# A change to a kernel

A Trainium2 kernel in raw Bass. Each change is traced through the code before it is run; then its result is given, and at the end why.

## The inputs

From the reference program:

~~~python
kernel_name = 'mk_metaformer_d1_conv_nhwc256_391ef7'
~~~

The reference program's inputs, by name, type and shape:

~~~text
x: float32 [4, 64, 64, 256]
L0_ffn_W_gat: float32 [256, 16]
L0_ffn_att_src: float32 [4, 4]
L0_ffn_att_dst: float32 [4, 4]
L0_ffn_b_gat: float32 [16]
L0_ffn_ln_gamma: float32 [16]
L0_ffn_ln_beta: float32 [16]
L0_ffn_W1: float32 [4, 256, 512]
L0_ffn_b1: float32 [4, 512]
L0_ffn_W2: float32 [4, 512, 256]
L0_ffn_b2: float32 [4, 256]
L0_ffn_edge_index: int32 [2, 1048576]
~~~

## The kernel

This version passes the check below. Parts that the changes do not touch are left out, as marked.

~~~python
import numpy as np
import concourse.bass as bass
from concourse import mybir
F32 = mybir.dt.float32
BF16 = mybir.dt.bfloat16
I32 = mybir.dt.int32
ALU = mybir.AluOpType
ACT = mybir.ActivationFunctionType
AX = mybir.AxisListType
P = 128
IMAGES, SIDE, D = 4, 64, 256
M = SIDE * SIDE
TOKENS = IMAGES * M
TILES = TOKENS // P
PAIRS = TILES // 2
PAIRS_OF_IMAGE = M // P // 2
DC = D // P
BANK = 512
CORR_CHUNKS = M // BANK
EXPERTS, HEADS, HID = 4, 4, 512
HC = HID // P
GAT = HEADS * EXPERTS
TAB = HEADS + GAT + HEADS
LN_C_EPS, LN_T_EPS, LN_G_EPS = 1e-6, 1e-5, 1e-5
EDGES = 1048576
ECOLS = EDGES // P
ECHUNK = 512
EQ = 4
CHUNK = EQ * P
MAX_CHUNKS = EDGES // CHUNK + TILES
CHUNK_COLS = (MAX_CHUNKS + 8 + P - 1) // P
# ... lines 32 to 35 left out
MASKED = -1.0e30
SUPER = P
GROUPS = SUPER // 4
# ... lines 39 to 46 stand in the diff
C_BEFORE = C_WINDOW + 2 * P - 1
C_PICK = C_BEFORE + 3 * GROUPS
C_LIFT = C_PICK + GROUPS
C_ALL = C_LIFT + 1
C_NET = C_ALL
WIRES = P
# ... lines 53 to 67 left out
    for at in range(0, WIRES, 2 * p):
# ... lines 69 to 74 left out
TICKS = len(GROUP_STAGES) + 1
# ... lines 76 to 95 left out
def shape_constants():
    c = np.zeros((P, C_TOTAL), np.float32)
    r = np.arange(P)
# ... lines 99 to 105 stand in the diff
    c[:, C_BEFORE:C_BEFORE + 3 * GROUPS] = r[:, None] < 4 * (np.arange(3 * GROUPS) % GROUPS)[None, :]
    g = r[:3 * GROUPS]
# ... lines 108 to 145 left out
class Tally:
    def __init__(self, engine, sem, base=0):
        self.engine, self.sem, self.base, self.n = engine, sem, base, 0
    def mark(self, instruction):
        self.n += 1
        return instruction.then_inc(self.sem, 1)
    def wait(self):
        self.engine.wait_ge(self.sem, self.base + self.n)
    def then(self, instruction):
        self.mark(instruction)
        self.wait()
class Buffers:
    pass
def build(nc, x, w_gat, att_src, att_dst, b_gat, ln_gamma, ln_beta, w1, b1, w2, b2, edges, consts, out):
    sb = nc.alloc_sbuf_tensor
    sem = nc.alloc_semaphore
    def scratch(name, shape, dt=F32):
        return nc.dram_tensor(name, shape, dt, kind="Internal").ap()
    settled = [sem(f"settled_{e}") for e in ("vector", "gpsimd", "sync", "tensor")]
    xnt_d = scratch("xnt_d", [P, DC, TOKENS])
    hk_d = scratch("hk_d", [P, DC, TOKENS])
    x2_d = scratch("x2_d", [TILES, P, D])
    y_d = scratch("y_d", [TILES, P, EXPERTS * D])
    table_d = scratch("table_d", [TOKENS, TAB])
# ... lines 170 to 172 left out
    chunk_tile_d = scratch("chunk_tile_d", [CHUNK_COLS, P], I32)
    loops_d = scratch("loops_d", [1, 2], I32)
# ... lines 175 to 184 stand in the diff
    cst = sb("cst", [P, C_ALL], F32)
    net = sb("net", [P, TICKS, WIRES], F32)
# ... lines 187 to 193 stand in the diff
    psum = nc.alloc_psum_tensor("psum", [P, 8, BANK], F32)
    ident = cst[:, C_IDENT:C_IDENT + P]
    ones = cst[:, C_ONES:C_ONES + P]
    iota = cst[:, C_IOTA:C_IOTA + P]
    def carve(first, shape, dt=F32):
        n = int(np.prod(shape))
        width = n if dt in (F32, I32) else n // 2
        v = arena[:, first:first + width]
        if dt is not F32:
            v = v.bitcast(dt)
        if len(shape) == 2:
            return v.rearrange("p (a b) -> p a b", a=shape[0])
        if len(shape) == 3:
            return v.rearrange("p (a b c) -> p a b c", a=shape[0], b=shape[1])
        return v
    b = Buffers()
    b.arena, b.att_dst, b.att_src, b.b1, b.b1s, b.b2 = (
        arena, att_dst, att_src, b1, b1s, b2)
    b.b2s, b.b_gat, b.carve, b.chunk_tile_d, b.consts, b.counts = (
        b2s, b_gat, carve, chunk_tile_d, consts, counts)
    b.cst, b.edges, b.eps, b.gat, b.gathered_d, b.ident = (
        cst, edges, eps, gat, gathered_d, ident)
    b.iota, b.iota_bf, b.ln_beta, b.ln_gamma, b.loops_d, b.ones = (
        iota, iota_bf, ln_beta, ln_gamma, loops_d, ones)
    b.ones_bf, b.order_bf, b.out_t, b.place_d, b.psum, b.rank_bf = (
        ones_bf, order_bf, out_t, place_d, psum, rank_bf)
    b.sb, b.sem, b.settled, b.sorted_d, b.table_d, b.w1 = (
        sb, sem, settled, sorted_d, table_d, w1)
    b.w1s, b.w2, b.w2s, b.w_gat, b.words_d, b.wtab = (
# ... lines 223 to 229 stand in the diff
    segment_max(nc, b)
# ... lines 231 to 233 left out
def prepare(nc, b):
    sem, carve, psum = b.sem, b.carve, b.psum
    const_in, weight_in = sem("const_in"), sem("weight_in")
    consts_cast = sem("consts_cast")
# ... lines 238 to 243 left out
    xt_out = [sem(f"xt_out{s}") for s in range(2)]
# ... lines 245 to 252 stand in the diff
    hi4 = carve(at + 3072, [ECHUNK], I32)
# ... lines 254 to 259 stand in the diff
    xn = [carve(at + 8704 + 1024 * s, [4, D]) for s in range(2)]
    xt = [b.xnt[:, :, s * 512:s * 512 + 512] for s in range(2)]
# ... lines 262 to 277 left out
    with nc.Block() as block:
        @block.sync
        def _(sp):
            sp.dma_start(b.cst[:], b.consts[:, 0:C_ALL]).then_inc(const_in, 16)
            sp.dma_start(b.net[:].rearrange("p t w -> p (t w)"), b.consts[:, C_NET:]).then_inc(const_in, 16)
            for n, v in enumerate((b.att_src.rearrange("h e -> (h e)"), b.att_dst.rearrange("h e -> (h e)"), b.b_gat,
                                   b.ln_gamma, b.ln_beta)):
                sp.dma_start(b.gat[:, n, :], v.rearrange("(o k) -> o k", o=1).broadcast_to([P, GAT])).then_inc(
# ... lines 286 to 288 left out
            with sp.Fori(0, N_E) as i:
                for s in range(2):
                    sp.wait_ge(edges_read, (i * 2 + s) if s == 0 else i * 2)
                    col = (i * 2 + s) * ECHUNK
# ... lines 293 to 300 stand in the diff
            for s in range(2):
                sp.dma_start(xs[s], x_q[s]).then_inc(x_in[s], 16)
            with sp.Fori(0, N_X) as i:
                for s in range(2):
                    sp.wait_ge(turned_copied, i * 2 + s + 1)
                    tok = (i * 2 + s) * 512
                    sp.dma_start(b.xnt_d[:, :, bass.ds(tok, 512)], xt[s]).then_inc(xt_out[s], 16)
                    sp.dma_start(b.hk_d[:, :, bass.ds(tok, 512)], ht[s]).then_inc(xt_out[s], 16)
# ... lines 309 to 315 stand in the diff
                sp.wait_ge(x_in[s], 16 * (N_X + 1))
        @block.vector
        def _(dve):
            t = Tally(dve, dve_step)
            nc.vector.memset(b.eps[:, 0:1], LN_C_EPS)
            nc.vector.memset(b.eps[:, 1:2], LN_T_EPS)
# ... lines 322 to 340 stand in the diff
                    t = Tally(dve, dve_step, base=k * STEPS + base)
# ... lines 342 to 354 stand in the diff
                        cols = slice(u * 64, u * 64 + 64)
                        nc.vector.tensor_tensor(hot16[h], hi4[:, cols].unsqueeze(2).broadcast_to([P, 64, 16]),
                                                b.iota[:, 0:16].unsqueeze(1).broadcast_to([P, 64, 16]), ALU.is_equal)
                        nc.vector.tensor_tensor(hot8[h], lo3[:, cols].unsqueeze(2).broadcast_to([P, 64, 8]),
                                                     b.iota[:, 0:8].unsqueeze(1).broadcast_to([P, 64, 8]),
                                                     ALU.is_equal).then_inc(hot_ready, 1)
                    dve.wait_ge(hot_used, (k + 1) * SUBS)
                    dve.wait_ge(edges_read, k)
                    nc.vector.tensor_tensor(b.counts[:], b.counts[:], psum[:, 0, 0:64], ALU.add).then_inc(
# ... lines 364 to 366 left out
            with dve.Fori(0, N_X) as i:
                for s in range(2):
# ... lines 369 to 374 left out
                    dve.sem_inc(b.settled[0], 1)
# ... lines 376 to 378 left out
                    nc.vector.tensor_scalar(var, mv[:, s, :, 1], LN_C_EPS, None, ALU.add).then_inc(stats_ready, 1)
# ... lines 380 to 414 left out
        def _(act):
# ... lines 416 to 419 left out
            with act.Fori(0, N_E) as i:
                for s in range(2):
                    k = i * 2 + s
                    act.wait_ge(words_made, k + 1)
                    act.dma_start(b.words_d[:, bass.ds(k * ECHUNK, ECHUNK)], words[:, s, :]).then_inc(word_out[s], 16)
            with act.Fori(0, N_X) as i:
                for s in range(2):
# ... lines 427 to 431 left out
                    for c in range(DC):
                        nc.scalar.activation(xt[s][:, c, :], psum[:, xt_bank[s][c], :], ACT.Copy)
                        last = nc.scalar.activation(ht[s][:, c, :], psum[:, ht_bank[s][c], :], ACT.Copy)
# ... lines 435 to 447 stand in the diff
    digits = carve(at + 3392, [2, P], BF16)
# ... lines 449 to 457 left out
    loops_i = carve(at + 3018, [2], I32)
# ... lines 459 to 470 stand in the diff
    place_made, small_made = sem("place_made"), sem("small_made")
    hot_ready, count_ready, count_copied, base_sum_ready, carry_sum_ready, carry_ready = (
        sem("rank_hot_ready"), sem("count_ready"), sem("count_copied"), sem("base_sum_ready"),
# ... lines 474 to 483 stand in the diff
                                    b.cst[:, C_FOLD:C_FOLD + 16].unsqueeze(2).broadcast_to([P, 16, 8]),
                                    ALU.mult).then_inc(fold_ready, 1)
# ... lines 486 to 491 left out
            nc.vector.tensor_scalar(carry[:, 0, :], starts, float(CHUNK), None, ALU.mult).then_inc(base_ready, 1)
# ... lines 493 to 498 left out
            t.then(nc.vector.tensor_tensor(before, ends.unsqueeze(1).broadcast_to([P, CHUNK_COLS, P]),
                                           b.cst[:, C_CID:C_CID + CHUNK_COLS].unsqueeze(2).broadcast_to(
                                               [P, CHUNK_COLS, P]), ALU.is_le))
            t.then(nc.vector.tensor_reduce(tile_f, before, AX.X, ALU.add))
# ... lines 503 to 513 stand in the diff
                    dve.wait_ge(base_sum_ready, k + 1)
                    t = Tally(dve, digit_step, base=k * 5)
                    t.then(nc.vector.tensor_copy(base_i[0:3 * GROUPS, :], psum[0:3 * GROUPS, 6, 0:P]))
                    for d in range(3):
                        r = slice(d * GROUPS, (d + 1) * GROUPS)
                        t.then(nc.vector.tensor_scalar(digit_i[r, :], base_i[r, :], 8 * d, 255,
                                                       ALU.logical_shift_right, ALU.bitwise_and))
# ... lines 521 to 530 stand in the diff
                t.then(nc.vector.tensor_scalar(over, v, BIG, 2.0 * BIG, ALU.is_lt, ALU.mult))
                if n >= 2:
                    dve.wait_ge(place_out[n % 2], 16)
# ... lines 534 to 539 stand in the diff
            nc.tensor.matmul(psum[:, 0, 0:P], b.ones, spread.rearrange("p a c -> p (a c)"), start=True,
                             stop=True).then_inc(totals_ready, 1)
            pe.wait_ge(base_ready, 1)
            def count(slot, g, bank):
                for j in range(4 * g, 4 * g + 4):
# ... lines 545 to 550 stand in the diff
                nc.tensor.matmul(psum[0:3 * GROUPS, 6, 0:P], lies_before, count_bf, start=True, stop=False)
                nc.tensor.matmul(psum[0:3 * GROUPS, 6, 0:P], b.ones[0:1, 0:3 * GROUPS], carry[0:1, s, :], start=False,
# ... lines 553 to 556 left out
            def ranks(k, s, first):
                bases(k, s)
                pe.wait_ge(digit_step, (k + 1) * 5)
                for g in range(GROUPS):
                    hs = hot[s][:, 4 * g:4 * g + 4, :]
                    out = psum[:, g % 4, :]
                    if not first or g >= 4:
                        pe.wait_ge(rank_used, k * GROUPS + (g - 3) if g >= 3 else k * GROUPS - (3 - g))
# ... lines 565 to 567 left out
                    for q in range(3):
                        nc.tensor.matmul(out[:, (q + 1) * P:], b.ones_bf[:],
# ... lines 570 to 596 stand in the diff
            with nc.allow_non_contiguous_dma("a few words"):
                sp.dma_start(b.chunk_tile_d.rearrange("q p -> p q"), tile_i).then_inc(small_out, 16)
            sp.dma_start(b.loops_d[:, :], loops_i[0:1, :]).then_inc(small_out, 16)
            for n in range(4):
                sp.wait_ge(place_made, n + 1)
                sp.dma_start(b.place_d[:, n * quarter:(n + 1) * quarter], place_i[:, n % 2, :]).then_inc(
# ... lines 603 to 606 left out
def pool_rows(nc, b):
    sem, carve, psum, sb = b.sem, b.carve, b.psum, b.sb
# ... lines 609 to 624 left out
    var = sb("var", [P, 2], F32)
    rs = sb("rs", [P, 2], F32)
# ... lines 627 to 633 stand in the diff
    carried = [sem(f"carried{g}") for g in range(2)]
    picked, resid_in, x2_ready, x2_out = sem("picked"), sem("resid_in"), sem("x2_ready"), sem("x2_out")
# ... lines 636 to 650 left out
    STEPS = 8
# ... lines 652 to 657 left out
        at = [min(PER_PAIR * n // FRONT_STEPS, PER_PAIR) for n in (step, step + 1)]
        return [divmod(n, TICKS) for n in range(*at)]
    with nc.Block() as block:
        @block.sync
        def _(sp):
            def load_rows(i):
                sp.dma_start(rows[:], b.xnt_d[:, :, bass.ds(i * (2 * P), 2 * P)]).then_inc(rows_in, 16)
# ... lines 665 to 677 left out
                sp.wait_ge(tn_ready, i + 1)
                sp.dma_start(x2[:], of(x_p, nxt)).then_inc(resid_in, 16)
# ... lines 680 to 685 stand in the diff
            for image in range(1, IMAGES + 1):
                first = PAIRS_OF_IMAGE * (image - 1) - 3 + (image > 1)
# ... lines 688 to 691 left out
                if image < IMAGES:
# ... lines 693 to 695 left out
                    sp.dma_start(b.xnt[:], b.hk_d[:, :, image * M:(image + 1) * M]).then_inc(hk_in, 16)
# ... lines 697 to 704 left out
        def _(pe):
            def front(i, j, t):
                if j == 0 and t == 0:
                    pe.wait_ge(hk_in, (i // PAIRS_OF_IMAGE + 1) * 16)
                    pe.wait_ge(rows_in, (i + 1) * 16)
                for s in range(SLOTS):
                    before = j * TICKS + t
# ... lines 712 to 716 left out
                    flat = z[s][:].rearrange("p n q -> p (n q)")
# ... lines 718 to 748 left out
            def table(i):
# ... lines 750 to 766 left out
            def down(i, e):
                pe.wait_ge(gelu_ready, (i * EXPERTS + (e + 1)) * HC)
# ... lines 769 to 792 left out
            for j in range(ROUNDS):
# ... lines 794 to 799 stand in the diff
            period(PAIRS - 1, False, True)
# ... lines 801 to 806 left out
        def _(dve):
            def residual(i):
# ... lines 809 to 816 left out
                dve.sem_inc(b.settled[0], 1)
# ... lines 818 to 859 left out
        def _(act):
            def front(i, j, t):
                for s in range(SLOTS):
                    act.wait_ge(fe_ready[s], i * PER_PAIR + (j * TICKS + t + 1))
                    bank = psum[:, 2 * s:2 * s + 2, :]
                    flat = z[s][:].rearrange("p n q -> p (n q)").rearrange("p (n q) -> p n q", n=2)
                    if t == 0:
                        last = nc.scalar.activation(flat, bank, ACT.Abs, bias=b.cst[:, C_LIFT:C_LIFT + 1],
                                                    scale=1.0 / D)
                    elif t < TICKS - 1:
                        last = nc.scalar.activation(flat, bank, ACT.Abs)
                    else:
# ... lines 872 to 875 left out
                        last = nc.scalar.activation(fresh_v[:, :, at:at + UNIT_GROUPS * WIRES], bank, ACT.Copy,
                                                    bias=-1.0)
# ... lines 878 to 896 left out
            def table(i):
# ... lines 898 to 962 left out
        def _(pool):
            per_sem = SCAT // SCAT_SEMS
            with pool.Fori(0, ECOLS // SCAT // 2) as i:
                for s in range(2):
# ... lines 967 to 973 left out
                    pool.sem_inc(b.settled[1], 1)
# ... lines 975 to 979 left out
            for k in range(SCAT_SEMS):
                pool.wait_ge(scattered[k], ECOLS // SCAT_SEMS * 16)
# ... lines 982 to 987 left out
def segment_max(nc, b):
    sem, carve, psum = b.sem, b.carve, b.psum
    table = carve(0, [TILES, TAB])
    top = carve(TILES * TAB, [TILES, HEADS])
    at = TILES * (TAB + HEADS)
# ... lines 993 to 998 left out
    best = [carve(at + 16 * s + 12, [HEADS]) for s in range(2)]
# ... lines 1000 to 1005 stand in the diff
    source_ready, spread_ready, turned, best_ready, dve_step = (
        sem("source_ready"), sem("spread_ready"), sem("max_turned"), sem("best_ready"), sem("dve_step_max"))
# ... lines 1008 to 1011 left out
    with nc.Block() as block:
        @block.sync
        def _(sp):
            sp.dma_start(tiles_i[0:1, :], b.chunk_tile_d.rearrange("q p -> (q p)").rearrange("(o k) -> o k", o=1)
# ... lines 1016 to 1024 stand in the diff
                    sp.wait_ge(source_ready, i * 2 + (s + 1))
                    sp.dma_start(word[s], chunk(sorted_c, i * 2 + (s + 2))).then_inc(word_in[s], 16)
# ... lines 1027 to 1031 left out
            for s in range(2):
                sp.wait_ge(word_in[s], (pairs + 1) * 16)
                sp.sem_inc(b.settled[2], 1)
                sp.wait_ge(store_out[s], pairs * 16)
                sp.sem_inc(b.settled[2], 1)
        @block.vector
        def _(dve):
            def take_apart(i, s):
                dve.wait_ge(word_in[s], (i + 1) * 16)
                nc.vector.tensor_scalar(source[s], word[s], 8, None, ALU.logical_shift_right)
                nc.vector.tensor_scalar(low[s], word[s], 255, None, ALU.bitwise_and).then_inc(source_ready, 1)
                dve.wait_ge(source_ready, i * 2 + (s + 1))
                nc.vector.tensor_tensor(other[s], b.iota.unsqueeze(1).broadcast_to([P, EQ, P]),
                                        low[s].unsqueeze(2).broadcast_to([P, EQ, P]),
# ... lines 1046 to 1054 stand in the diff
                for s in range(2):
                    for q in range(EQ):
# ... lines 1057 to 1059 left out
                    nc.vector.tensor_tensor(
                        spread[s], other[s].unsqueeze(1).broadcast_to([P, HEADS, EQ, P]),
                        got[s][:, :, 0:HEADS].rearrange("p q h -> p h q").unsqueeze(3).broadcast_to(
                            [P, HEADS, EQ, P]), ALU.add).then_inc(spread_ready, 1)
                    dve.wait_ge(spread_ready, i * 2 + (s + 1))
                    take_apart(i + 1, s)
                for s in range(2):
# ... lines 1067 to 1070 left out
                    dve.wait_ge(best_ready, i * 4 + (2 * s + 2))
                    t = top[:, bass.ds(tile, 1), :].rearrange("p o h -> p (o h)")
# ... lines 1073 to 1079 stand in the diff
                    pe.wait_ge(spread_ready, i * 2 + (s + 1))
                    pe.wait_ge(best_ready, i * 4 + (2 * s - 2 if s else 0))
                    for h in range(HEADS):
                        for q in range(EQ):
                            last = nc.tensor.transpose(psum[:, 4 * s + h, q * P:(q + 1) * P], spread[s][:, h, q, :],
                                                       b.ident)
# ... lines 1086 to 1092 stand in the diff
                    pool.wait_ge(source_ready, i * 2 + (s + 1))
                    pool.wait_ge(spread_ready, (i * 2 + s) if s == 0 else i * 2)
                    pool.wait_ge(store_out[s], i * 16)
                    pool.sem_inc(b.settled[1], 1)
                    for q in range(EQ):
                        pool.indirect_dma_start(
                            out=got[s][:, q, :], out_offset=None, in_=b.table_d[:, :],
                            in_offset=bass.IndirectOffsetOnAxis(ap=source[s][:, q:q + 1], axis=0),
                            bounds_check=TOKENS - 1, oob_is_err=False).then_inc(got_in[s][q], 16)
def segment_sum(nc, b):
    sem, carve, psum = b.sem, b.carve, b.psum
    W = HEADS + GAT
    table = carve(0, [TILES, TAB])
    top = carve(TILES * TAB, [TILES, HEADS])
    at = TILES * (TAB + HEADS)
    sums = carve(at, [TILES, W])
    info = carve(at + TILES * W, [TILES, 2 * HEADS])
# ... lines 1110 to 1113 left out
    raw = carve(at, [TILES, HEADS])
    at += TILES * HEADS
    R = range(SUM_SLOTS)
# ... lines 1117 to 1123 left out
    at += 80 * SUM_SLOTS
    hot = [carve(at + 512 * s, [EQ, P]) for s in R]
# ... lines 1126 to 1137 stand in the diff
    def chunk(view, c):
        return view[bass.ds(c, 1)].rearrange("o p q -> (o p) q")
    def leaky(dve, t, v):
        t.then(nc.vector.scalar_tensor_tensor(v, v, 0.2, v, ALU.mult, ALU.max))
    with nc.Block() as block:
        @block.sync
        def _(sp):
            sp.dma_start(tiles_i[0:1, :], b.chunk_tile_d.rearrange("q p -> (q p)").rearrange("(o k) -> o k", o=1)
                         ).then_inc(setup_in, 16)
            sp.dma_start(loops_i[0:1, :], b.loops_d[:, :]).then_inc(setup_in, 16)
            sp.wait_ge(setup_in, 32)
# ... lines 1149 to 1155 left out
            for s in R:
                sp.wait_ge(chunk_in[s], rounds * 32)
                sp.sem_inc(b.settled[2], 1)
        @block.vector
        def _(dve):
            t = Tally(dve, info_step)
            t.then(nc.vector.tensor_copy(info[:, :, 0:HEADS], table[:, :, HEADS + GAT:]))
# ... lines 1163 to 1169 stand in the diff
                first = i * N
                for s in R:
                    dve.wait_ge(chunk_in[s], (i + 1) * 32)
                    nc.vector.tensor_scalar(low[s], word[s], 255, None, ALU.bitwise_and).then_inc(low_ready, 1)
                for s in R:
                    dve.wait_ge(low_ready, first + (s + 1))
                    dve.wait_ge(summed, first)
                    nc.vector.tensor_tensor(hot[s], b.iota.unsqueeze(1).broadcast_to([P, EQ, P]),
                                            low[s].unsqueeze(2).broadcast_to([P, EQ, P]),
                                            ALU.is_equal).then_inc(hot_ready, 1)
                for s in R:
                    dve.wait_ge(looked_up, first + (s + 1))
# ... lines 1182 to 1186 left out
                for s in R:
                    dve.wait_ge(exp_ready, first + (s + 1))
                    nc.vector.tensor_tensor(
# ... lines 1190 to 1192 left out
                        ALU.mult).then_inc(value_ready, 1)
                for s in R:
                    dve.wait_ge(summed, first + (s + 1))
# ... lines 1196 to 1200 left out
        def _(pe):
# ... lines 1202 to 1204 left out
            with pe.Fori(0, rounds) as i:
                first = i * N
                for s in R:
                    pe.wait_ge(hot_ready, first + (s + 1))
                    pe.wait_ge(copied, first)
# ... lines 1210 to 1212 left out
                for s in R:
                    pe.wait_ge(copied, first + (s + 1))
                    pe.wait_ge(z_step, first * 3)
                    pe.wait_ge(added, first + 1)
# ... lines 1217 to 1222 left out
                for s in R:
                    pe.wait_ge(value_ready, first + (s + 1))
# ... lines 1225 to 1228 left out
        @block.scalar
# ... lines 1230 to 1235 stand in the diff
                    act.wait_ge(turned, first + (s + 1))
                    act.wait_ge(looked_up, first)
                    nc.scalar.activation(hot_t[s].rearrange("p q e -> p (q e)"), psum[:, s, :], ACT.Copy).then_inc(
                        copied, 1)
                for s in R:
                    act.wait_ge(z_step, (first + (s + 1)) * 3)
                    act.wait_ge(summed, first)
                    nc.scalar.activation(value[s][:, :, 0:HEADS], z[s], ACT.Exp).then_inc(exp_ready, 1)
def route(nc, b):
    sem, carve, psum = b.sem, b.carve, b.psum
    W = HEADS + GAT
    table = carve(0, [TILES, TAB])
    at = TILES * (TAB + HEADS)
    sums = carve(at, [TILES, W])
    info = carve(at + TILES * W, [TILES, 2 * HEADS])
# ... lines 1251 to 1330 left out
    sem, carve = b.sem, b.carve
# ... lines 1332 to 1409 left out
~~~

## The check

Each version is built for the chip and then run in the instruction-level simulator with its race detector on. The run must end, and the outputs must be finite and agree with the reference within bounds. A version can fail by a data race, a semaphore race, a deadlock, NaN or inf, wrong values, a read of memory that it has not written, or a refusal by the build. The simulator fills memory that was never written with NaN and refuses most reads of bytes that still belong to an earlier tile.

## Change 1, to the kernel above

~~~diff
--- before.py
+++ after.py
@@ -39,8 +39,11 @@
 SCAT = 128
 SCAT_SEMS = 8
 SUM_SLOTS = 4
+RING_GROUPS, LAG = 4, 2
+HI_AT = 7 * M + M // 2
+LOW_AT = HI_AT + (ECOLS + SUPER) // 2
 C_IDENT, C_RANK, C_ONES, C_IOTA = 0, P, 2 * P, 3 * P
-C_DIAG = 4 * P
+C_DIAG = 5 * P
 C_FOLD = C_DIAG + 64
 C_CID = C_FOLD + 16
 C_WINDOW = C_CID + CHUNK_COLS
@@ -99,7 +102,7 @@
     c[:, C_IDENT:C_IDENT + P] = np.eye(P)
     c[:, C_RANK:C_RANK + P] = (r[:, None] < r[None, :]) + BIG * np.eye(P)
     c[:, C_ONES:C_ONES + P] = 1.0
-    c[:, C_IOTA:C_IOTA + P] = r[None, :]
+    c[:, C_IOTA:C_IOTA + 2 * P] = np.arange(2 * P)[None, :]
     c[:, C_DIAG:C_DIAG + 64] = (r[:, None] // 16) == (np.arange(64)[None, :] // 8)
     c[:, C_FOLD:C_FOLD + 16] = (r[:, None] % 16) == np.arange(16)[None, :]
     c[:, C_WINDOW + P - 1] = 1.0
@@ -175,10 +178,10 @@
     gathered_d = scratch("gathered_d", [CHUNK_COLS * P, P, EQ * TAB])
     x_t = x.rearrange("b h w d -> (b h w) d").rearrange("(t p) d -> t p d", p=P)
     out_t = out.rearrange("b h w d -> (b h w) d").rearrange("(t p) d -> t p d", p=P)
-    arena = sb("arena", [P, 6 * M], F32)
-    xnt = sb("xnt", [P, DC, M], F32)
-    w1s = sb("w1s", [P, EXPERTS, DC, HID], F32)
-    w2s = sb("w2s", [P, EXPERTS, HC, D], F32)
+    arena = sb("arena", [P, 10 * M], F32)
+    xnt = arena[:, 6 * M:8 * M].rearrange("p (c m) -> p c m", c=DC)
+    w1s = arena[:, 8 * M:9 * M].rearrange("p (e c f) -> p e c f", e=EXPERTS, c=DC)
+    w2s = arena[:, 9 * M:10 * M].rearrange("p (e m f) -> p e m f", e=EXPERTS, m=HC)
     b1s = sb("b1s", [P, EXPERTS, HC], F32)
     b2s = sb("b2s", [EXPERTS, D], F32)
     wtab = sb("wtab", [P, DC, TAB], F32)
@@ -187,7 +190,9 @@
     gat = sb("gat", [P, 5, GAT], F32)
     rank_bf = sb("rank_bf", [P, P], BF16)
     ones_bf = sb("ones_bf", [P, P], BF16)
-    iota_bf = sb("iota_bf", [P, P], BF16)
+    iota_bf = sb("iota_bf", [P, 2, P], BF16)
+    many = sb("many", [P, TILES], F32)
+    last_row = sb("last_row", [P, TAB], F32)
     order_bf = sb("order_bf", [P, C_ALL - C_WINDOW], BF16)
     eps = sb("eps", [P, 3], F32)
     counts = sb("counts", [P, 64], F32)
@@ -223,7 +228,7 @@
         w1s, w2, w2s, w_gat, words_d, wtab)
     b.x2_d, b.x_t, b.xnt, b.xnt_d, b.y_d = (
         x2_d, x_t, xnt, xnt_d, y_d)
-    b.hk_d, b.net = hk_d, net
+    b.hk_d, b.net, b.many, b.last_row = hk_d, net, many, last_row
     prepare(nc, b)
     rank(nc, b)
     pool_rows(nc, b)
@@ -245,8 +250,9 @@
     stats_ready, std_ready, normed, turned, turned_copied = (
         sem("stats_ready"), sem("std_ready"), sem("normed"), sem("turned"), sem("turned_copied"))
     dve_step = sem("dve_step_prepare")
-    hi_all = carve(0, [ECOLS + SUPER], BF16)
-    at = (ECOLS + SUPER) // 2
+    hi_all = carve(HI_AT, [ECOLS + SUPER], BF16)
+    low_all = carve(LOW_AT, [ECOLS + SUPER], BF16)
+    at = 0
     src_in = carve(at, [2, ECHUNK], I32)
     dst_in = carve(at + 1024, [2, ECHUNK], I32)
     words = carve(at + 2048, [2, ECHUNK], I32)
@@ -254,6 +260,8 @@
     lo3 = carve(at + 3584, [ECHUNK], I32)
     lo7 = carve(at + 4096, [ECHUNK], I32)
     hi = carve(at + 4608, [ECHUNK], I32)
+    code = carve(at + 13312, [ECHUNK], I32)
+    beyond = carve(at + 13824, [ECHUNK], I32)
     hot16 = [carve(at + 5120 + 512 * s, [64, 16], BF16) for s in range(2)]
     hot8 = [carve(at + 6144 + 256 * s, [64, 8], BF16) for s in range(2)]
     xs = [carve(at + 6656 + 1024 * s, [4, D]) for s in range(2)]
@@ -293,8 +301,6 @@
                     sp.dma_start(src_in[:, s, :], edges_v[0, :, bass.ds(col, ECHUNK)]).then_inc(edge_in[s], 16)
                     sp.dma_start(dst_in[:, s, :], edges_v[1, :, bass.ds(col, ECHUNK)]).then_inc(edge_in[s], 16)
             for e in range(EXPERTS):
-                sp.dma_start(b.w1s[:, e], b.w1[e].rearrange("(c p) f -> p c f", p=P)).then_inc(weight_in, 16)
-                sp.dma_start(b.w2s[:, e], b.w2[e].rearrange("(m p) f -> p m f", p=P)).then_inc(weight_in, 16)
                 with nc.allow_non_contiguous_dma("biases by hidden unit"):
                     sp.dma_start(b.b1s[:, e, :], b.b1[e].rearrange("(m p) -> p m", p=P)).then_inc(weight_in, 16)
             sp.dma_start(b.b2s[:], b.b2[:, :]).then_inc(weight_in, 16)
@@ -309,7 +315,7 @@
                     nxt = ((i * 2 + s + 2) % (TILES // 4))
                     sp.dma_start(xs[s], x_q[bass.ds(nxt, 1)].rearrange("o p q d -> (o p) q d")).then_inc(x_in[s], 16)
             sp.wait_ge(fill_out, 64)
-            sp.wait_ge(weight_in, 16 * (3 * EXPERTS + 1))
+            sp.wait_ge(weight_in, 16 * (EXPERTS + 1))
             for s in range(2):
                 sp.wait_ge(xt_out[s], 32 * N_X)
                 sp.wait_ge(word_out[s], 16 * N_E)
@@ -322,19 +328,21 @@
             nc.vector.memset(b.eps[:, 2:3], LN_G_EPS)
             nc.vector.memset(fill, SENTINEL).then_inc(fill_ready, 1)
             nc.vector.memset(b.counts[:], 0.0)
-            nc.vector.memset(hi_all[:, ECOLS:], 200.0)
+            nc.vector.memset(hi_all[:, ECOLS:], 512.0)
+            nc.vector.memset(low_all[:, ECOLS:], 0.0)
             dve.wait_ge(const_in, 16 * 8)
             nc.vector.tensor_copy(b.rank_bf[:], b.cst[:, C_RANK:C_RANK + P])
             nc.vector.tensor_copy(b.ones_bf[:], b.ones)
             nc.vector.tensor_copy(b.order_bf[:], b.cst[:, C_WINDOW:C_ALL])
-            nc.vector.tensor_copy(b.iota_bf[:], b.iota).then_inc(consts_cast, 1)
+            nc.vector.tensor_copy(b.iota_bf[:].rearrange("p a c -> p (a c)"),
+                                  b.cst[:, C_IOTA:C_IOTA + 2 * P]).then_inc(consts_cast, 1)
             for c in range(DC):
                 for n, at_ in ((0, 0), (1, HEADS + GAT)):
                     t.then(nc.vector.tensor_tensor(tmp[:], b.wtab[:, c, HEADS:HEADS + GAT], b.gat[:, n, :], ALU.mult))
                     t.then(nc.vector.tensor_reduce(b.wtab[:, c, at_:at_ + HEADS],
                                                    tmp[:].rearrange("p (h e) -> p h e", h=HEADS), AX.X, ALU.add))
             base = t.n
-            STEPS = 1
+            STEPS = 5
             with dve.Fori(0, N_E) as i:
                 for s in range(2):
                     k = i * 2 + s
@@ -342,13 +350,18 @@
                     dve.wait_ge(edge_in[s], (i + 1) * 32)
                     dve.wait_ge(word_out[s], i * 16)
                     dst, src = dst_in[:, s, :], src_in[:, s, :]
-                    nc.vector.tensor_scalar(hi4, dst, 10, None, ALU.logical_shift_right)
-                    nc.vector.tensor_scalar(lo3, dst, 7, 7, ALU.logical_shift_right, ALU.bitwise_and)
+                    nc.vector.tensor_scalar(lo7, dst, P - 1, None, ALU.bitwise_and)
                     nc.vector.tensor_scalar(hi, dst, 7, None, ALU.logical_shift_right)
-                    nc.vector.tensor_scalar(lo7, dst, P - 1, None, ALU.bitwise_and)
+                    nc.vector.tensor_scalar(low_all[:, bass.ds(k * ECHUNK, ECHUNK)], lo7, 1.0, None, ALU.add)
                     t.then(nc.vector.tensor_scalar(words[:, s, :], src, float(TOKENS - 1), 256.0, ALU.min, ALU.mult))
-                    nc.vector.tensor_scalar(hi_all[:, bass.ds(k * ECHUNK, ECHUNK)], hi, 200.0, None, ALU.min)
+                    nc.vector.tensor_scalar(beyond, hi, float(TILES), 8.0 * TILES, ALU.is_ge, ALU.mult)
+                    t.then(nc.vector.tensor_scalar(code, src, float(TOKENS - 1), float(TILES), ALU.is_ge, ALU.mult))
+                    t.then(nc.vector.tensor_tensor(code, code, hi, ALU.bitwise_or))
                     nc.vector.tensor_tensor(words[:, s, :], words[:, s, :], lo7, ALU.bitwise_or).then_inc(words_made, 1)
+                    t.then(nc.vector.tensor_tensor(code, code, beyond, ALU.bitwise_or))
+                    nc.vector.tensor_scalar(hi4, code, 3, None, ALU.logical_shift_right)
+                    nc.vector.tensor_scalar(hi_all[:, bass.ds(k * ECHUNK, ECHUNK)], code, 512.0, None, ALU.min)
+                    t.then(nc.vector.tensor_scalar(lo3, code, 7, None, ALU.bitwise_and))
                     for u in range(SUBS):
                         h = u % 2
                         dve.wait_ge(hot_used, k * SUBS + max(u - 1, 0))
@@ -435,13 +448,20 @@
                     last.then_inc(turned_copied, 1)
 def rank(nc, b):
     sem, carve, psum = b.sem, b.carve, b.psum
-    hi_all = carve(0, [ECOLS + SUPER], BF16)
-    at = (ECOLS + SUPER) // 2
+    RING = 4 * RING_GROUPS
+    PAIR_OF_HOTS = 2 * SUPER * P
+    flat = b.arena[:].bitcast(BF16)
+    hot = [carve(s * SUPER * P // 2, [SUPER, P], BF16) for s in range(2)]
+    gone = carve(PAIR_OF_HOTS // 2, [RING, P], BF16)
+    steps = carve((PAIR_OF_HOTS + RING * P) // 2, [RING, P], BF16)
+    at = PAIR_OF_HOTS // 2 + RING * P
     places = carve(at, [ECOLS])
     at += ECOLS
-    hot = [carve(at, [SUPER, P], BF16),
-           b.xnt[:].rearrange("p c m -> p (c m)").bitcast(BF16)[:, 0:SUPER * P].rearrange("p (j c) -> p j c", c=P)]
-    at += SUPER * P // 2 - 2048
+    sums_of = [carve(at, [P + 2]), carve(at + 256, [P + 1]), carve(at + 512, [P])]
+    low_s = [carve(at + 768 + P * s, [P]) for s in range(2)]
+    at += 1024 - 2048
+    hi_all = carve(HI_AT, [ECOLS + SUPER], BF16)
+    low_all = carve(LOW_AT, [ECOLS + SUPER], BF16)
     count_bf = carve(at + 3072, [P], BF16)
     base_i = carve(at + 3136, [P], I32)
     digit_i = carve(at + 3264, [P], I32)
@@ -459,12 +479,12 @@
     tile_f = carve(at + 3020, [CHUNK_COLS])
     tile_i = carve(at + 3040, [CHUNK_COLS], I32)
     quarter = ECOLS // 4
-    over = b.xnt[:, 0, 0:quarter]
-    place_i = b.xnt[:, 1, :].bitcast(I32).rearrange("p (s n) -> p s n", s=2)
+    over = carve(0, [quarter])
+    place_i = carve(quarter, [2, quarter], I32)
     window = b.order_bf[:, 0:2 * P - 1]
     lies_before = b.order_bf[:, C_BEFORE - C_WINDOW:C_PICK - C_WINDOW]
     pick = b.order_bf[0:3 * GROUPS, C_PICK - C_WINDOW:C_ALL - C_WINDOW]
-    before = b.xnt[:, 0, :].rearrange("p (a c) -> p a c", c=P)[:, 0:CHUNK_COLS, :]
+    before = carve(0, [CHUNK_COLS, P])
     dve_step, fold_ready, totals_ready, base_ready = (
         sem("dve_step_rank"), sem("fold_ready"), sem("totals_ready"), sem("base_ready"))
     small_out, place_out = sem("small_out"), [sem(f"place_out{s}") for s in range(2)]
@@ -474,10 +494,18 @@
         sem("carry_sum_ready"), sem("carry_ready"))
     digit_step, rank_ready, rank_used = sem("digit_step"), sem("rank_ready"), sem("rank_used")
     SUPERS = ECOLS // SUPER
+    low_copied, step_ready, gone_used, gone_step, many_ready, many_turned = (
+        sem("low_copied"), sem("step_ready"), sem("gone_used"), sem("gone_step"), sem("many_ready"),
+        sem("many_turned"))
+    def hot_pair(slot, j):
+        here, there = slot * SUPER * P + j * P, PAIR_OF_HOTS + (j - 1) % RING * P
+        return flat[:, here:here + 2 * (there - here)].rearrange("p (two c) -> p two c", two=2)[:, :, 0:P]
     with nc.Block() as block:
         @block.vector
         def _(dve):
             t = Tally(dve, dve_step)
+            nc.vector.memset(b.many[:], 0.0)
+            nc.vector.memset(sums_of[0], 0.0)
             t.then(nc.vector.tensor_tensor(masked, b.counts[:], b.cst[:, C_DIAG:C_DIAG + 64], ALU.mult))
             t.then(nc.vector.tensor_reduce(fold, masked.rearrange("p (j l) -> p l j", l=8), AX.X, ALU.add))
             nc.vector.tensor_tensor(spread, fold.unsqueeze(1).broadcast_to([P, 16, 8]),
@@ -503,11 +531,26 @@
             nc.vector.tensor_scalar(tile_i, tile_f, float(TILES - 1), None, ALU.min).then_inc(small_made, 1)
             def one_hot(slot, n, super_):
                 for j in range(4 * n, 4 * n + 4):
-                    last = nc.vector.tensor_scalar(hot[slot][:, j, :], b.iota_bf[:],
-                                                   hi_all[:, bass.ds(super_ * SUPER + j, 1)], None, ALU.is_equal)
+                    tile = hi_all[:, bass.ds(super_ * SUPER + j, 1)]
+                    if slot == 0 and j == 0:
+                        nc.vector.tensor_scalar(hot[slot][:, j, :], b.iota_bf[:, 0, :], tile, None, ALU.is_equal)
+                        last = nc.vector.tensor_scalar(gone[:, (j - 1) % RING, :], b.iota_bf[:, 1, :], tile, None, ALU.is_equal)
+                    else:
+                        last = nc.vector.tensor_scalar(hot_pair(slot, j), b.iota_bf[:], tile, None, ALU.is_equal)
                 last.then_inc(hot_ready, 1)
+            def add_gone(k):
+                dve.wait_ge(gone_used, (k + 1) * GROUPS)
+                t = Tally(dve, gone_step, base=k * 3)
+                sums, first, second = sums_of
+                t.then(nc.vector.tensor_copy(sums[:, 0:P], psum[:, 5, 0:P]))
+                t.then(nc.vector.tensor_tensor(first, sums[:, 0:P + 1], sums[:, 1:P + 2], ALU.subtract))
+                t.then(nc.vector.tensor_tensor(second, first[:, 0:P], first[:, 1:P + 1], ALU.subtract))
+                nc.vector.tensor_tensor(b.many[:], b.many[:], second, ALU.add).then_inc(many_ready, 1)
             for n in range(GROUPS):
+                if n >= RING_GROUPS:
+                    dve.wait_ge(gone_used, n - RING_GROUPS + 1)
                 one_hot(0, n, 0)
+            dve.wait_ge(gone_used, GROUPS + 1 - RING_GROUPS)
             with dve.Fori(0, SUPERS // 2) as i:
                 for s in range(2):
                     k = i * 2 + s
@@ -521,10 +564,14 @@
                     t.mark(nc.vector.tensor_copy(digits[0:3 * GROUPS, s, :], digit_i[0:3 * GROUPS, :]))
                     for g in range(GROUPS):
                         one_hot(1 - s, g, k + 1)
+                        dve.wait_ge(gone_used, (k + 1) * GROUPS + g + 2 - RING_GROUPS)
+                        dve.sem_inc(b.settled[0], 1)
                         dve.wait_ge(rank_ready, k * GROUPS + g + 1)
                         nc.vector.tensor_reduce(places[:, bass.ds(k * SUPER + g * 4, 4)],
                                                 psum[:, g % 4, :].rearrange("p (q c) -> p q c", c=P), AX.X,
                                                 ALU.max).then_inc(rank_used, 1)
+                        if g == 1:
+                            add_gone(k)
             dve.wait_ge(rank_used, SUPERS * GROUPS)
             for n in range(4):
                 v = places[:, n * quarter:(n + 1) * quarter]
@@ -534,6 +581,8 @@
                 nc.vector.scalar_tensor_tensor(place_i[:, n % 2, :], v, -BIG, over, ALU.add, ALU.add).then_inc(
                     place_made, 1)
                 dve.wait_ge(place_made, n + 1)
+            dve.wait_ge(many_turned, 1)
+            nc.vector.tensor_copy(b.many[:], psum[:, 5, 0:P])
         @block.tensor
         def _(pe):
             pe.wait_ge(fold_ready, 1)
@@ -545,6 +594,15 @@
                     last = nc.tensor.matmul(psum[:, bank, 0:P], window[:, P - 1 - j:2 * P - 1 - j], hot[slot][:, j, :],
                                             start=(j == 0), stop=(j == SUPER - 1))
                 return last
+            def gone_by_token(super_, g, first=False):
+                n = super_ * GROUPS + g
+                pe.wait_ge(step_ready, n + 1)
+                if g == 0 and not first:
+                    pe.wait_ge(gone_step, super_ * 3 - 2)
+                for j in range(4 * g, 4 * g + 4):
+                    last = nc.tensor.matmul(psum[:, 5, 0:P], gone[:, (j - 1) % RING, :], steps[:, j % RING, :],
+                                            start=(j == 0), stop=(j == SUPER - 1))
+                last.then_inc(gone_used, 1)
             def bases(k, s):
                 pe.wait_ge(count_copied, k + 1)
                 pe.wait_ge(carry_ready, k)
@@ -570,27 +628,55 @@
                                          hs[:, q:q + 1, :].broadcast_to([P, 3 - q, P]), start=False, stop=False)
                     nc.tensor.matmul(out, b.rank_bf[:], hs, start=False, stop=True).then_inc(rank_ready, 1)
                     pe.wait_ge(hot_ready, (k + 1) * GROUPS + (g + 1))
-                    last = count(1 - s, g, 4 + (1 - s))
-                last.then_inc(count_ready, 1)
+                    last = count(1 - s, g, 4)
+                    if g == GROUPS - 1:
+                        last.then_inc(count_ready, 1)
+                    if g >= LAG:
+                        gone_by_token(k + 1, g - LAG)
+                for g in range(GROUPS - LAG, GROUPS):
+                    gone_by_token(k + 1, g)
             for g in range(GROUPS):
                 pe.wait_ge(hot_ready, g + 1)
                 last = count(0, g, 4)
-            last.then_inc(count_ready, 1)
+                if g == GROUPS - 1:
+                    last.then_inc(count_ready, 1)
+                if g >= LAG:
+                    gone_by_token(0, g - LAG, True)
+            for g in range(GROUPS - LAG, GROUPS):
+                gone_by_token(0, g, True)
             ranks(0, 0, True)
             ranks(1, 1, False)
             with pe.Fori(1, SUPERS // 2) as i:
                 for s in range(2):
                     ranks(i * 2 + s, s, False)
+            pe.wait_ge(many_ready, SUPERS)
+            nc.tensor.transpose(psum[:, 5, 0:P], b.many[:], b.ident).then_inc(many_turned, 1)
         @block.scalar
         def _(act):
+            def steps_of(super_, s):
+                if not isinstance(super_, int):
+                    act.wait_ge(step_ready, super_ * GROUPS)
+                nc.scalar.activation(low_s[s], low_all[:, bass.ds(super_ * SUPER, SUPER)], ACT.Copy).then_inc(
+                    low_copied, 1)
+                act.wait_ge(low_copied, super_ + 1)
+                for g in range(GROUPS):
+                    n = super_ * GROUPS + g
+                    if not (isinstance(n, int) and n < RING_GROUPS):
+                        act.wait_ge(gone_used, n - (RING_GROUPS - 1))
+                    for j in range(4 * g, 4 * g + 4):
+                        last = nc.scalar.activation(steps[:, j % RING, :], b.iota, ACT.Relu,
+                                                    bias=low_s[s][:, j:j + 1], scale=-1.0)
+                    last.then_inc(step_ready, 1)
+            steps_of(0, 0)
             with act.Fori(0, SUPERS // 2) as i:
                 for s in range(2):
                     k = i * 2 + s
                     act.wait_ge(count_ready, k + 1)
                     act.wait_ge(carry_sum_ready, k)
-                    nc.scalar.activation(count_bf, psum[:, 4 + s, 0:P], ACT.Copy).then_inc(count_copied, 1)
+                    nc.scalar.activation(count_bf, psum[:, 4, 0:P], ACT.Copy).then_inc(count_copied, 1)
                     act.wait_ge(carry_sum_ready, k + 1)
                     nc.scalar.activation(carry[0:1, 1 - s, :], psum[0:1, 7, 0:P], ACT.Copy).then_inc(carry_ready, 1)
+                    steps_of(k + 1, 1 - s)
         @block.sync
         def _(sp):
             sp.wait_ge(small_made, 1)
@@ -627,7 +713,7 @@
     rt = sb("rt", [P, 2], F32)
     word_s = sb("word_s", [P, 2, SCAT], I32)
     place_s = sb("place_s", [P, 2, SCAT], I32)
-    hk_in, rows_in = sem("hk_in"), sem("rows_in")
+    hk_in, rows_in, weight_in = sem("hk_in"), sem("rows_in"), sem("ffn_weight_in")
     fe_ready = [sem(f"fe_ready{s}") for s in range(SLOTS)]
     fe_copied = [sem(f"fe_copied{s}") for s in range(SLOTS)]
     sorted_ = [sem(f"sorted{g}") for g in range(2)]
@@ -680,6 +766,9 @@
             sp.dma_start(b.xnt[:], b.hk_d[:, :, 0:M]).then_inc(hk_in, 16)
             load_rows(0)
             sp.dma_start(x2[:], of(x_p, 0)).then_inc(resid_in, 16)
+            for e in range(EXPERTS):
+                sp.dma_start(b.w1s[:, e], b.w1[e].rearrange("(c p) f -> p c f", p=P)).then_inc(weight_in, 16)
+                sp.dma_start(b.w2s[:, e], b.w2[e].rearrange("(m p) f -> p m f", p=P)).then_inc(weight_in, 16)
             for i in range(2):
                 first_stages_done(i)
                 load_rows(i + 1)
@@ -794,6 +883,7 @@
                 for t in range(TICKS):
                     front(0, j, t)
             period(0, True, False)
+            pe.wait_ge(weight_in, 32 * EXPERTS)
             period(1, True, True)
             with pe.Fori(2, PAIRS - 1) as i:
                 period(i, True, True)
@@ -1000,6 +1090,9 @@
     got = [carve(at + 32 + 96 * s, [EQ, TAB]) for s in range(2)]
     other = [carve(at + 224 + 512 * s, [EQ, P]) for s in range(2)]
     spread = [carve(at + 1248 + 2048 * s, [HEADS, EQ, P]) for s in range(2)]
+    none = carve(at + 1248 + 4096, [TILES])
+    counted = carve(at + 1248 + 4096 + TILES, [TILES, HEADS])
+    counted_step = sem("max_counted_step")
     setup_in, word_in, store_out = (sem("max_setup_in"), [sem(f"word_in{s}") for s in range(2)],
                                     [sem(f"gathered_out{s}") for s in range(2)])
     got_in = [[sem(f"got_in{s}_{q}") for q in range(EQ)] for s in range(2)]
@@ -1016,9 +1109,10 @@
                          ).then_inc(setup_in, 16)
             sp.dma_start(loops_i[0:1, :], b.loops_d[:, :]).then_inc(setup_in, 16)
             sp.dma_start(table, b.table_d.rearrange("(t p) f -> p t f", p=P)).then_inc(setup_in, 16)
+            sp.dma_start(b.last_row[:], b.table_d[TOKENS - 1:TOKENS, :].broadcast_to([P, TAB])).then_inc(setup_in, 16)
             for s in range(2):
                 sp.dma_start(word[s], sorted_c[s]).then_inc(word_in[s], 16)
-            sp.wait_ge(setup_in, 48)
+            sp.wait_ge(setup_in, 64)
             pairs = sp.value_load(loops_i[0:1, 0:1], min_val=1, max_val=MOST_PAIRS)
             with sp.Fori(0, pairs) as i:
                 for s in range(2):
@@ -1046,9 +1140,14 @@
                                         ALU.not_equal).then_inc(dve_step, 1)
                 dve.wait_ge(dve_step, (i * 2 + s) * 2 + 1)
                 nc.vector.tensor_scalar(other[s], other[s], MASKED, None, ALU.mult).then_inc(dve_step, 1)
-            dve.wait_ge(setup_in, 48)
+            dve.wait_ge(setup_in, 64)
             pairs = dve.value_load(loops_i[0:1, 0:1], min_val=1, max_val=MOST_PAIRS)
-            nc.vector.tensor_copy(top, table[:, :, 0:HEADS]).then_inc(best_ready, 1)
+            t = Tally(dve, counted_step)
+            t.then(nc.vector.tensor_scalar(none, b.many[:], 0.0, MASKED, ALU.is_equal, ALU.mult))
+            t.then(nc.vector.tensor_tensor(counted, none.unsqueeze(2).broadcast_to([P, TILES, HEADS]),
+                                           b.last_row[:, 0:HEADS].unsqueeze(1).broadcast_to([P, TILES, HEADS]),
+                                           ALU.add))
+            nc.vector.tensor_tensor(top, counted, table[:, :, 0:HEADS], ALU.max).then_inc(best_ready, 1)
             for s in range(2):
                 take_apart(0, s)
             with dve.Fori(0, pairs) as i:
@@ -1073,7 +1172,7 @@
                     nc.vector.tensor_tensor(t, t, best[s], ALU.max).then_inc(best_ready, 1)
         @block.tensor
         def _(pe):
-            pe.wait_ge(setup_in, 48)
+            pe.wait_ge(setup_in, 64)
             pairs = pe.value_load(loops_i[0:1, 0:1], min_val=1, max_val=MOST_PAIRS)
             with pe.Fori(0, pairs) as i:
                 for s in range(2):
@@ -1086,7 +1185,7 @@
                     last.then_inc(turned, 1)
         @block.gpsimd
         def _(pool):
-            pool.wait_ge(setup_in, 48)
+            pool.wait_ge(setup_in, 64)
             pairs = pool.value_load(loops_i[0:1, 0:1], min_val=1, max_val=MOST_PAIRS)
             with pool.Fori(0, pairs) as i:
                 for s in range(2):
@@ -1126,12 +1225,15 @@
     at += 512 * SUM_SLOTS
     hot_t = [carve(at + 512 * s, [EQ, P]) for s in R]
     at += 512 * SUM_SLOTS
+    less = carve(at, [TILES, HEADS])
+    at += TILES * HEADS
     assert at <= 6 * M
     sem_ = lambda n: sem("sum_" + n)
     setup_in, chunk_in = sem_("setup_in"), [sem_(f"chunk_in{s}") for s in R]
     info_step, low_ready, hot_ready, turned, copied, looked_up, z_step, exp_ready, value_ready, summed, added = (
         sem_("info_step"), sem_("low_ready"), sem_("hot_ready"), sem_("turned"), sem_("copied"), sem_("looked_up"),
         sem_("z_step"), sem_("exp_ready"), sem_("value_ready"), sem_("summed"), sem_("added"))
+    counted_exp = sem_("counted_exp")
     sorted_c = b.sorted_d.rearrange("(c p q) o -> c p (q o)", p=P, q=EQ)
     N = SUM_SLOTS
     MOST = (MAX_CHUNKS + N) // N
@@ -1163,7 +1265,21 @@
             t.then(nc.vector.tensor_tensor(raw, top, info[:, :, 0:HEADS], ALU.add))
             leaky(dve, t, raw)
             t.then(nc.vector.tensor_copy(info[:, :, HEADS:], raw))
-            nc.vector.memset(sums, 0.0).then_inc(added, 1)
+            t.then(nc.vector.tensor_tensor(less, info[:, :, 0:HEADS],
+                                           b.last_row[:, 0:HEADS].unsqueeze(1).broadcast_to([P, TILES, HEADS]),
+                                           ALU.add))
+            leaky(dve, t, less)
+            t.then(nc.vector.tensor_tensor(less, less, raw, ALU.subtract))
+            t.then(nc.vector.tensor_scalar(less, less, 0.0, None, ALU.min))
+            dve.wait_ge(counted_exp, 1)
+            t.then(nc.vector.tensor_tensor(sums[:, :, 0:HEADS], less,
+                                           b.many[:].unsqueeze(2).broadcast_to([P, TILES, HEADS]), ALU.mult))
+            for h in range(HEADS):
+                for e in range(EXPERTS):
+                    f = HEADS + h * EXPERTS + e
+                    last = nc.vector.tensor_scalar(sums[:, :, f], sums[:, :, h], b.last_row[:, f:f + 1], None,
+                                                   ALU.mult)
+            last.then_inc(added, 1)
             dve.wait_ge(setup_in, 32)
             rounds = dve.value_load(loops_i[0:1, 1:2], min_val=1, max_val=MOST)
             with dve.Fori(0, rounds) as i:
@@ -1230,6 +1346,8 @@
         def _(act):
             act.wait_ge(setup_in, 32)
             rounds = act.value_load(loops_i[0:1, 1:2], min_val=1, max_val=MOST)
+            act.wait_ge(info_step, 8)
+            nc.scalar.activation(less, less, ACT.Exp).then_inc(counted_exp, 1)
             with act.Fori(0, rounds) as i:
                 first = i * N
                 for s in R:
~~~

### Trace

1. Hunks in order.
 - Constants: RING_GROUPS, LAG, HI_AT, LOW_AT; C_IOTA is now 2P wide.
 - Build: `xnt`, `w1s`, `w2s` become slices of a 10*M arena; `many`, `last_row` are new; `iota_bf` is doubled.
 - prepare: weight DMAs removed; `hi_all` moved; `low_all`, `code`, `beyond` added; STEPS 1 to 5; edge words recoded.
 - rank: new layout; ring buffers `gone` and `steps`; PSUM bank 5; count only in bank 4; six semaphores.
 - pool_rows: weight loads with a new `weight_in`.
 - segment_max: `last_row` DMA, setup_in 64, `none` and `counted`.
 - segment_sum: `less`, `counted_exp`, seeded `sums`.

2. Space and layout. The old arena 6M plus xnt 2M plus w1s M plus w2s M is 10M words, so the arena sum is unchanged at 163840 B. New bytes are cst 512, iota_bf 256, many 512, last_row 96; the full total cannot be formed.
 HI_AT = 28672 + 2048 = 30720; LOW_AT = 30720 + 4160 = 34880; end 39040, under 40960. `xt` uses xnt columns 0..1023, whose second half ends at 28672 + 1024 = 29696, below 30720. `ht` and the remaining prepare offsets are left out.

3. Weights. They overlap `low_all`, so the loads had to leave prepare. In prepare the SP wait is 16*(EXPERTS+1): four b1s and one b2s, which agrees. In pool_rows eight DMAs make 128, and `pe.wait_ge(weight_in, 32 * EXPERTS)` precedes `period(1, True, True)`. The body of period is left out.

4. Edge recoding, values. For dst tile hi < 128 and a src below 16383, code = hi, so hi4 and lo3 are as before. For src clamped to 16383, code = 128 + hi, hi4 >= 16, no match in hot16. For hi >= 128, 1024 is ORed in and `min 512` is exact in bf16. The marks per trip are words, code, or-hi, or-beyond, lo3: five, equal to STEPS.

5. Edge recoding, order on VectorE. The sequence is `tensor_scalar(lo7, dst, P - 1, ...)`, `tensor_scalar(hi, dst, 7, ...)`, then `tensor_scalar(low_all[...], lo7, 1.0, None, ALU.add)`. Is the read of `lo7` ordered after its write? None of the three carries an increment, and the first `t.then` comes afterwards, on `words`. The waits at the top of the trip are `edge_in` and `word_out`, both before the write.
 The Trainium skill's VectorE page says its drain does not make a same-engine read-after-write safe, and that a semaphore is needed; it also reports that one intervening op removed the stale read on the chip. Here `hi` intervenes, so silicon may give the right value, but no semaphore gives the order a race detector can count.
 The old sequence put a waited `words` between `hi`/`lo7` and their readers. The new lines likewise wait on each `code` step, even with `words | lo7` standing between two of them. This one pair has no such wait, in trip 0 and in every later trip. It stays open.

6. The other pairs here: `beyond` is written before two `t.then`s and read after them; `hi` is read by the OR after the waited `code`; hi4 and hi_all follow the waited OR; hot16 follows the waited lo3. These close.

7. rank addresses. hot 0..16384 words, gone 16384..17408, steps to 18432, places to 26624, sums and low_s to 27648; at = 25600, so at+2048 = 27648 and digits end at 29120, below 30720. For hot_pair, slot 0, j=1: 32768-128 = 32640; j=16: 34688-2048 = 32640; slot 1, j=127: 34560-32640 = 1920. Every step is positive and below 32768; j=0 of slot 0 would be 34688 and is split out.

8. Ring. Group n reuses slots of group n-4, needing gone_used >= n-3. The prologue waits `n - RING_GROUPS + 1`; before the loop it waits 29 for group 32; inside, after group N, it waits N-2, which is what N+1 needs. ACT waits `n - (RING_GROUPS - 1)`. All match. PE consumes group g-2 after group g's hot_ready, so `gone` is written by then, and step_ready covers `steps`.

9. Deadlock? DVE at g needs gone group g-3 of the next super, done by PE in trip g-1, which depends on earlier DVE reduces and one-hots and on ACT's ring. At g=2 PE waits gone_step 3k+1, produced by `add_gone(k)` at g=1, which needs gone_used (k+1)*32 from the previous tail. At k=63 super 64 reads the padding 512 and low 0, both memset. No cycle appears.

10. PSUM. Bank 4 is rewritten in ranks(k) only after bases(k) has waited count_copied k+1. Bank 5 is copied by DVE before the gone_step mark on which the next first matmul waits. The final transpose follows many_ready 64. `place_i` and `over` overlay hot[0] groups 0..23; rank_ready of the last g=31 follows those counts in PE order. Closed.

11. Arithmetic. S[c] sums relu(lo+1-c), and its second difference is 1 only at c=lo, with zero columns 128 and 129. `many` is read-modify-written per super, with waited digit_step instructions between trips, so it is ordered.

12. segment_max waits 16*4 = 64 on all four readers; best_ready still gets one initial increment. segment_sum: marks before `less` exp are copy, raw, leaky, copy, add, leaky, subtract, min = 8, matching `act.wait_ge(info_step, 8)`; DVE then waits counted_exp. `sums` heads are waited before the feature products, and `added` gets one increment. Closed.

13. Forecast. The ring, banks and later phases hold on the printed lines. The one open place is `lo7` to `low_all` in prepare, a same-engine read-after-write with no wait, met on the first trip. A data race is forecast. The doubt is whether the detector accepts the intervening op.

Verdict before the run: it fails with a data race (chance of passing: 36 in 100).

### Result

The version failed with a data race.

~~~text
RaceCondition: Single-core race (core 0)
READ(arena) without proper synchronization with prior op WRITE(arena) which is DVE instruction #20, but this READ is only synchronized with DVE instructions through #19.
Prior Instruction I-194 : DVE TensorScalarPtr wait:S[word_out0]>=R[DVE_tmp_191] out=[dt.int32@arena_set+4096:[[40960, 128], [1, 512]]] in=[dt.int32@arena_set+1024:[[40960, 128], [1, 512]], 127] op0=AluOpType.bitwise_and reverse0=False op1=AluOpType.bypass reverse1=False apply_transpose=False is_tensor_scalar_addr=False is_scalar_tensor_tensor=False is_tensor_tensor_scan=False negate_second_output=False 
Current Instruction I-206 : DVE TensorScalarPtr out=[dt.bfloat16@arena_set:R[DVE_tmp_204][[81920, 128], [1, 512]]] in=[dt.int32@arena_set+4096:[[40960, 128], [1, 512]], 1] op0=AluOpType.add reverse0=False op1=AluOpType.bypass reverse1=False apply_transpose=False is_tensor_scalar_addr=False is_scalar_tensor_tensor=False is_tensor_tensor_scan=False negate_second_output=False 
~~~

## Trying a fix

Step 5 found it: prior I-194, DVE #20, writes `lo7`; current I-206 reads it into `low_all`, synchronized only through #19. The sum must follow a wait covering `lo7`; the waited `words` step already supplies one, so moving the sum below it leaves `STEPS` at 5.

~~~diff
--- before.py
+++ after.py
@@ -353,6 +353,6 @@
                     nc.vector.tensor_scalar(lo7, dst, P - 1, None, ALU.bitwise_and)
                     nc.vector.tensor_scalar(hi, dst, 7, None, ALU.logical_shift_right)
+                    t.then(nc.vector.tensor_scalar(words[:, s, :], src, float(TOKENS - 1), 256.0, ALU.min, ALU.mult))
                     nc.vector.tensor_scalar(low_all[:, bass.ds(k * ECHUNK, ECHUNK)], lo7, 1.0, None, ALU.add)
-                    t.then(nc.vector.tensor_scalar(words[:, s, :], src, float(TOKENS - 1), 256.0, ALU.min, ALU.mult))
                     nc.vector.tensor_scalar(beyond, hi, float(TILES), 8.0 * TILES, ALU.is_ge, ALU.mult)
                     t.then(nc.vector.tensor_scalar(code, src, float(TOKENS - 1), float(TILES), ALU.is_ge, ALU.mult))
~~~

The waited `words` mark follows `lo7` on VectorE, so the moved read is ordered, and the next waited `code` step covers the write of `low_all`. No count or address changes. The remaining risk is a second fault hidden behind this first-trip stop, in the ring of `gone` and `steps` or in left-out lines; the printed waits there agree, so a pass is more likely than not. Chance of passing: 77 in 100.

The patched version passed the check.

The run confirms that the moved line closes the race and that no second fault hid behind it in the check; the patched version was not run on a chip. The patch cures the fault: the read now follows a wait that the trip already had. It adds no wait or mark and gives up no part of the change. No other printed place needs the same mending.

## Why change 1 failed

The Trainium skill's VectorE page gives the rule: the drain does not make a same-engine read-after-write safe, and AWS's compiler treats one as needing a semaphore. Before the change, the waited `words` instruction stood between the writes of `hi` and `lo7` and their readers.

Harm on a chip is unclear: that page reports that one intervening op removed the stale read in its measured cases, and the `hi` shift intervenes here.

The trace in hindsight. The forecast was right. Step 5 decided it: it named the exact pair and noted that the first waited mark follows the read. The doubt left in step 13, whether the detector accepts an intervening op as order, is settled: it does not. The recounted numbers hold: HI_AT 30720, LOW_AT 34880, end 39040, eight weight DMAs for 128, five marks per trip, eight marks before the exponential. Steps 2 and 3 left `ht`, other prepare offsets and the body of `period` open as unprinted. The pass of the patched version shows that the check finds no fault in the ring, bank 5 or the seeded sums.

To carry over. When VectorE instructions are reordered or a reader is inserted, check that between each write and its same-engine read the engine passes a wait that covers the write, such as one for an increment carried by the write or by a later compute instruction of that engine, or drains explicitly; an unrelated instruction between them is not a wait.
